# A change to a kernel

A Trainium2 kernel in Tile. Each change is traced through the code before it is run; then its result is given, and at the end why.

## The inputs

From the reference program:

~~~python
kernel_name = 'mk_adj_resnorm_d2_adj_512_871908'
def setup_inputs(seed: int = 0):
    np.random.seed(seed)
    _w = jnp.asarray
    def _rec_inputs():
        import jax
        import jax.numpy as jnp
        _gk = jax.random.key(seed)
        x = -0.001547 + 1.001 * jax.random.normal(jax.random.fold_in(_gk, 1), (128, 128, 512), jnp.float32)
        _a = jax.random.bernoulli(jax.random.fold_in(_gk, 2), 0.0625, (128, 128))
        _a = jnp.logical_or(_a, jnp.swapaxes(_a, -1, -2))
        _a = jnp.logical_or(_a, jnp.eye(128, dtype=bool))
        _af = _a.astype(jnp.float32)
        _af = _af * jax.random.uniform(jax.random.fold_in(_gk, 3), (128, 128), jnp.float32, 0.05, 0.237401)
        adj = _af
        return x, adj
    x, adj = _rec_inputs()
    def _L0_gnn_setup():
        import jax, jax.numpy as jnp
        import numpy as np
        key = jax.random.key(seed)
        k1, k2, k3, k4 = jax.random.split(key, 4)
        B, D, N = (4, 128, 512)
        scale = 1.0 / np.sqrt(2 * D)
        x = jax.random.normal(k1, (B, D, N), dtype=jnp.float32)
        W1 = jax.random.normal(k2, (D, D), dtype=jnp.float32) * scale
        W2 = jax.random.normal(k3, (D, D), dtype=jnp.float32) * scale
        b = jax.random.normal(k4, (D,), dtype=jnp.float32) * scale
        return {'x': x, 'W1': W1, 'W2': W2, 'b': b}
    _L0_gnn_all = _L0_gnn_setup()
    _L0_gnn_in = {k: v for k, v in _L0_gnn_all.items() if k in ('b', )}
    del _L0_gnn_all
    def _L1_gnn_setup():
        import jax, jax.numpy as jnp
        import numpy as np
        B, N, D, H = (16, 1025, 512, 8)
        LN_EPS = 1e-05
        def _make_mask(key, n):
            n_proto = n - 1
            adj = jax.random.bernoulli(key, 0.03, (n_proto, n_proto)).astype(jnp.float32)
            adj = jnp.clip(adj + adj.T + jnp.eye(n_proto, dtype=jnp.float32), 0.0, 1.0)
            mask = jnp.zeros((n, n), dtype=jnp.float32)
            mask = mask.at[0, :].set(1.0).at[:, 0].set(1.0)
            mask = mask.at[1:, 1:].set(adj)
            return mask
        key = jax.random.key(seed)
        ks = jax.random.split(key, 7)
        s = 1.0 / np.sqrt(D)
        return {'x': jax.random.normal(ks[0], (B, N, D), dtype=jnp.float32), 'w_qkv': jax.random.uniform(ks[1], (D, 3 * D), dtype=jnp.float32, minval=-s, maxval=s), 'w_proj': jax.random.uniform(ks[2], (D, D), dtype=jnp.float32, minval=-s, maxval=s), 'b_proj': jnp.zeros((D,), dtype=jnp.float32), 'ln_gamma': jnp.ones((D,), dtype=jnp.float32), 'ln_beta': jnp.zeros((D,), dtype=jnp.float32), 'attn_mask': _make_mask(ks[3], N)}
    _L1_gnn_all = _L1_gnn_setup()
    _L1_gnn_in = {k: v for k, v in _L1_gnn_all.items() if k in ('w_qkv', 'w_proj', 'b_proj', 'ln_gamma', 'ln_beta', )}
    del _L1_gnn_all
    return {
        "x": x,
        "adj": adj,
        "L0_gnn_b": _L0_gnn_in["b"],
        "L1_gnn_w_qkv": _L1_gnn_in["w_qkv"],
        "L1_gnn_w_proj": _L1_gnn_in["w_proj"],
        "L1_gnn_b_proj": _L1_gnn_in["b_proj"],
        "L1_gnn_ln_gamma": _L1_gnn_in["ln_gamma"],
        "L1_gnn_ln_beta": _L1_gnn_in["ln_beta"],
    }
~~~

## The kernel

This version passes the check below.

~~~python
from contextlib import ExitStack
import concourse.bass as bass
import concourse.tile as tile
from concourse import mybir
from concourse.masks import make_identity
from concourse._compat import with_exitstack
FP = mybir.dt.float32
FR = mybir.dt.float32r
I32 = mybir.dt.int32
AF = mybir.ActivationFunctionType
ALU = mybir.AluOpType
AX = mybir.AxisListType
H = 8
EPS = 1e-5
MASKED = -1e30
HIGH = -4096
HALF = 4096.0
@with_exitstack
def tile_adj_resnorm_d2(
    ctx: ExitStack,
    tc: tile.TileContext,
    x: bass.AP,
    adj: bass.AP,
    b0: bass.AP,
    w_qkv: bass.AP,
    w_proj: bass.AP,
    b_proj: bass.AP,
    ln_gamma: bass.AP,
    ln_beta: bass.AP,
    out: bass.AP,
):
    nc = tc.nc
    B, T, D = x.shape
    P = 128
    assert T == P and D == 512 and B % 4 == 0
    G = 4
    NG = B // G
    KC = D // P
    HD = D // H
    HP = H // 2
    scale = HD ** -0.5
    const = ctx.enter_context(tc.tile_pool(name="const", bufs=1))
    xpool = ctx.enter_context(tc.tile_pool(name="xpool", bufs=7))
    group = ctx.enter_context(tc.tile_pool(name="group", bufs=1))
    work = ctx.enter_context(tc.tile_pool(name="work", bufs=2))
    small = ctx.enter_context(tc.tile_pool(name="small", bufs=4))
    dram = ctx.enter_context(tc.tile_pool(name="dram", bufs=16, space=bass.MemoryType.DRAM))
    ps_1 = ctx.enter_context(tc.tile_pool(name="ps_1", bufs=4, space=bass.MemoryType.PSUM))
    ps_2 = ctx.enter_context(tc.tile_pool(name="ps_2", bufs=2, space=bass.MemoryType.PSUM))
    xs, x1s, rms, pa, mv0s, pts, hs, forms = {}, {}, {}, {}, {}, {}, {}, {}
    pps, qkTs, vs, pscs, es, ppts, eTs = {}, {}, {}, {}, {}, {}, {}
    pavs, oTs, xbs, pos, os, mv1s, norms = {}, {}, {}, {}, {}, {}, {}
    def load_x(b):
        xt = xpool.tile([P, D], FP, tag="xt", name=f"xt_{b}")
        nc.sync.dma_start(xt, x[b])
        xs[b] = xt
    adj_sb = const.tile([P, P], FP, name="adj_sb")
    nc.scalar.dma_start(adj_sb, adj)
    b0_sb = const.tile([P, 1], FP, name="b0_sb")
    nc.scalar.dma_start(b0_sb, b0.rearrange("(p o) -> p o", o=1))
    ident = const.tile([P, P], FP, name="ident")
    make_identity(nc, ident)
    adjT_ps = ps_1.tile([P, P], FP, tag="ps1", name="adjT_ps")
    nc.tensor.transpose(adjT_ps, adj_sb, ident)
    adjT = const.tile([P, P], FP, name="adjT")
    nc.vector.tensor_copy(adjT, adjT_ps)
    mask = const.tile([P, P], FP, name="mask")
    nc.vector.tensor_scalar(mask, adj_sb, 0.0, MASKED, op0=ALU.is_equal, op1=ALU.mult)
    mask_b = mask[:, None, :].to_broadcast([P, H, P])
    w_h = const.tile([P, KC, 3 * D], FR, name="w_h")
    w_l = const.tile([P, KC, 3 * D], FR, name="w_l")
    w_d = const.tile([P, KC, 3 * D], FR, name="w_d")
    raws = {}
    def part(c):
        if c < KC:
            return w_qkv[c * P : (c + 1) * P, 2 * D :], lambda w: w[:, c, 2 * D :]
        n, k = divmod(c - KC, 2)
        cs = slice(k * D + n * P, k * D + (n + 1) * P)
        return w_qkv[:, cs].rearrange("(c p) f -> p c f", p=P), lambda w: w[:, :, cs]
    def load_w(c):
        raws[c] = work.tile([P, D], FP, tag="o", bufs=5, name=f"wraw_{c}")
        src, _ = part(c)
        nc.sync.dma_start(raws[c] if c < KC else raws[c].rearrange("p (c f) -> p c f", c=KC), src)
    def split_w(c):
        dst = part(c)[1]
        shape = (lambda t: t) if c < KC else lambda t: t.rearrange("p (c f) -> p c f", c=KC)
        raw = raws.pop(c)
        wh = work.tile([P, D], FP, tag="xh", name=f"wh_{c}")
        nc.vector.tensor_scalar(wh.bitcast(I32), raw.bitcast(I32), HIGH, None, op0=ALU.bitwise_and)
        nc.scalar.copy(dst(w_h), shape(wh))
        nc.vector.tensor_tensor(raw, raw, wh, op=ALU.subtract)
        nc.scalar.activation(dst(w_l), shape(raw), AF.Copy, scale=HALF)
        nc.vector.scalar_tensor_tensor(
            dst(w_d), shape(wh), -1.0 / HALF, shape(raw), op0=ALU.mult, op1=ALU.add,
        )
    wproj_sb = const.tile([P, KC, D], FP, name="wproj_sb")
    def row(vec):
        return bass.AP(tensor=vec.tensor, offset=vec.offset, ap=[[0, P], [1, D]])
    bproj_sb = const.tile([P, D], FP, name="bproj_sb")
    gamma_sb = const.tile([P, D], FP, name="gamma_sb")
    mhalf = const.tile([P, G], FP, name="mhalf")
    nc.vector.memset(mhalf, -0.5)
    nc.scalar.activation(mhalf, mhalf, AF.Copy)
    def load_rest():
        nc.sync.dma_start(wproj_sb, w_proj.rearrange("(c p) f -> p c f", p=P))
        nc.sync.dma_start(bproj_sb, row(b_proj))
        nc.sync.dma_start(gamma_sb, row(ln_gamma))
    def norm_of(mv, n, name):
        ve = small.tile([P, n], FP, tag=f"ve{n}", name=f"ve_{name}")
        nc.gpsimd.tensor_scalar(ve, mv[:, :, 1], EPS, None, op0=ALU.add)
        r = small.tile([P, n], FP, tag=f"rstd{n}", name=f"rstd_{name}")
        nc.gpsimd.tensor_tensor(r, ve, mhalf[:, :n], op=ALU.pow)
        return r
    def shift_of(mv, r, n, name):
        nm = small.tile([P, n], FP, tag=f"nm{n}", name=f"nm_{name}")
        nc.gpsimd.tensor_scalar(nm, mv[:, :, 0], -1.0, None, op0=ALU.mult)
        nc.gpsimd.tensor_tensor(nm, nm, r, op=ALU.mult)
        return nm
    def stats(mv, src, name):
        st = small.tile([P, 6], FP, tag="bnst", name=f"st_{name}")
        nc.vector.bn_stats(st, src)
        nc.vector.bn_aggr(mv, st)
    def conv(b):
        g, i = divmod(b, G)
        if i == 0:
            rms[g] = small.tile([P, G], FP, tag="rm", name=f"rm_{g}")
        pa[b] = ps_1.tile([P, D], FP, tag="ps1", name=f"pa_{b}")
        nc.tensor.matmul(pa[b], adjT, xs[b], start=True, stop=True)
    def conv_max(b):
        g, i = divmod(b, G)
        nc.vector.tensor_reduce(rms[g][:, i : i + 1], pa.pop(b), AX.X, ALU.max)
    def relu_0(b, n):
        g, i = divmod(b, G)
        r = rms[g][:, i : i + n]
        nc.gpsimd.tensor_scalar(r, r, b0_sb, 0.0, op0=ALU.add, op1=ALU.max)
        if i == 0:
            mv0s[g] = small.tile([P, G, 2], FP, tag="mv0", name=f"mv0_{g}")
    def add_0(b):
        g, i = divmod(b, G)
        nc.scalar.activation(xs[b], xs[b], AF.Identity, bias=rms[g][:, i : i + 1])
    def stats_0(b):
        g, i = divmod(b, G)
        stats(mv0s[g][:, i, :], xs[b], f"0_{b}")
    def rstd_0(b, n):
        g, i = divmod(b, G)
        mv = mv0s[g][:, i : i + n, :]
        rstd = norm_of(mv, n, f"0_{b}")
        nm = shift_of(mv, rstd, n, f"0_{b}")
        for k in range(n):
            norms[b + k, 0] = rstd[:, k : k + 1], nm[:, k : k + 1]
    def norm_0(b):
        rstd, nm = norms.pop((b, 0))
        nc.scalar.activation(xs[b], xs[b], AF.Identity, bias=nm, scale=rstd)
    def keep_0(b):
        x1s[b] = dram.tile([P, D], FP, tag="x1", name=f"x1_{b}")
        nc.sync.dma_start(x1s[b], xs[b])
    def transpose_x(b):
        g, i = divmod(b, G)
        pts[b] = ps_1.tile([P, KC, P], FP, tag="ps1", name=f"ptx_{b}")
        xt = xs[b]
        for c in range(KC):
            nc.tensor.transpose(pts[b][:, c, :], xt[:, c * P : (c + 1) * P], ident)
    def split_x(b):
        g, i = divmod(b, G)
        if i == 0:
            forms[g] = [
                group.tile([P, KC, G, P], FR, tag=f"x{n}", name=f"x{n}_{g}") for n in "hld"
            ]
        fh, fl, fd = (f[:, :, i, :] for f in forms[g])
        pt = pts.pop(b)
        xh = work.tile([P, KC, P], FP, tag="xh", name=f"xh_{b}")
        nc.vector.tensor_scalar(xh.bitcast(I32), pt.bitcast(I32), HIGH, None, op0=ALU.bitwise_and)
        hs[b] = fh, xh
        nc.vector.tensor_tensor(fl, pt, xh, op=ALU.subtract)
        nc.vector.scalar_tensor_tensor(
            fd, fl.bitcast(FP), -HALF, xh, op0=ALU.mult, op1=ALU.add,
        )
    def split_high(b):
        nc.scalar.copy(*hs.pop(b))
    def product(key, two, terms):
        if two:
            pp = ps_2.tile([P, 2, D], FP, tag="ps2", name=f"pp_{key}")
            pm, pd = pp[:, 0, :], pp[:, 1, :]
        else:
            pm = ps_1.tile([P, D], FP, tag="ps1", name=f"pm_{key}")
            pd = ps_1.tile([P, D], FP, tag="ps1", name=f"pd_{key}")
        for kc in range(KC):
            h, l, _ = terms(kc)
            nc.tensor.matmul(pm, *h, start=(kc == 0), stop=False)
            nc.tensor.matmul(pm, *l, start=False, stop=(kc == KC - 1))
        for kc in range(KC):
            nc.tensor.matmul(pd, *terms(kc)[2], start=(kc == 0), stop=(kc == KC - 1))
        pps[key] = pm, pd
    def dense(g, j):
        parts = [*zip(forms[g], (w_h, w_l, w_d))]
        if j < G:
            product((g, j), j % 2 == 0, lambda kc: [(f[:, kc, j, :], w[:, kc, 2 * D :]) for f, w in parts])
            return
        c, k = divmod(j - G, 2)
        cs = slice(k * D + c * P, k * D + (c + 1) * P)
        product(
            (g, j), j % 2 == 0,
            lambda kc: [(w[:, kc, cs], f[:, kc].rearrange("p g t -> p (g t)")) for f, w in parts],
        )
    def dense_to(g, j):
        if g not in vs:
            vs[g] = group.tile([P, G, D], FP, tag="v", bufs=2, name=f"v_{g}")
            qkTs[g] = group.tile([P, 2 * KC, G, P], FP, tag="qkT", name=f"qkT_{g}")
        if j < G:
            return vs[g][:, j, :]
        c, k = divmod(j - G, 2)
        return qkTs[g][:, k * KC + c].rearrange("p g t -> p (g t)")
    def dense_main(g, j):
        nc.scalar.activation(dense_to(g, j), pps[g, j][0], AF.Copy, scale=1.0 + 1.0 / HALF)
    def dense_rest(g, j):
        dst = dense_to(g, j)
        nc.vector.tensor_tensor(dst, dst, pps.pop((g, j))[1], op=ALU.add)
    def scores(b):
        g, i = divmod(b, G)
        qkT = qkTs[g]
        pscs[b] = psc = ps_2.tile([P, 2, HP, P], FP, tag="ps2", name=f"psc_{b}")
        for hp in range(HP):
            for s in range(2):
                hs = slice(s * HD, (s + 1) * HD)
                nc.tensor.matmul(
                    psc[:, s, hp, :], qkT[hs, hp, i, :], qkT[hs, KC + hp, i, :],
                    start=True, stop=True,
                )
    def masked(b):
        e = work.tile([P, H, P], FP, tag="e", bufs=4, name=f"e_{b}")
        nc.vector.scalar_tensor_tensor(
            e, pscs.pop(b).rearrange("p s a m -> p (s a) m"), scale, mask_b,
            op0=ALU.mult, op1=ALU.add,
        )
        es[b] = e
    def row_max(b):
        nmax = small.tile([P, H], FP, tag="nmax", name=f"nmax_{b}")
        nc.vector.tensor_reduce(nmax, es[b], AX.X, ALU.max, negate=True)
        es[b] = es[b], nmax
    def exps(b):
        e, nmax = es[b]
        sums = small.tile([P, H], FP, tag="sums", name=f"sums_{b}")
        for j in range(H):
            nc.scalar.activation(
                e[:, j, :], e[:, j, :], AF.Exp, bias=nmax[:, j : j + 1],
                accum_out=sums[:, j : j + 1],
            )
        es[b] = e, sums
    def weights(b):
        e, sums = es[b]
        nc.vector.reciprocal(sums, sums)
        nc.vector.tensor_tensor(e, e, sums[:, :, None].to_broadcast([P, H, P]), op=ALU.mult)
    def transpose_e(b):
        e, _ = es.pop(b)
        ppts[b] = ps_2.tile([P, H, P], FP, tag="ps2", name=f"ppt_{b}")
        for j in range(H):
            nc.tensor.transpose(ppts[b][:, j, :], e[:, j, :], ident)
    def weights_T(b):
        eTs[b] = work.tile([P, H, P], FP, tag="eT", bufs=1, name=f"eT_{b}")
        nc.scalar.copy(eTs[b], ppts.pop(b))
    def attend(b):
        g, i = divmod(b, G)
        eT = eTs.pop(b)
        pavs[b] = ps_1.tile([P, HP, P], FP, tag="ps1", name=f"pav_{b}")
        for hp in range(HP):
            for s in range(2):
                h = 2 * hp + s
                nc.tensor.matmul(
                    pavs[b][s * HD : (s + 1) * HD, hp, :], vs[g][:, i, h * HD : (h + 1) * HD],
                    eT[:, s * HP + hp, :], start=True, stop=True,
                )
    def heads(b):
        oTs[b] = work.tile([P, HP, P], FP, tag="oT", name=f"oT_{b}")
        nc.scalar.copy(oTs[b], pavs.pop(b))
    def residual(b):
        xbs[b] = work.tile([P, D], FP, tag="xb", bufs=4, name=f"xb_{b}")
        nc.sync.dma_start(xbs[b], x1s.pop(b))
    def residual_beta(b):
        nc.gpsimd.dma_start(xbs[b], row(ln_beta), accum_op=ALU.add)
    def project(b):
        oT = oTs.pop(b)
        pos[b] = ps_1.tile([P, D], FP, tag="ps1", name=f"po_{b}")
        for c in range(KC):
            nc.tensor.matmul(
                pos[b], oT[:, c, :], wproj_sb[:, c, :], start=(c == 0), stop=(c == KC - 1),
            )
    def projected(b):
        os[b] = work.tile([P, D], FP, tag="o", bufs=5, name=f"o_{b}")
        nc.vector.tensor_tensor(os[b], pos.pop(b), bproj_sb, op=ALU.add)
        if b < B - G:
            nc.gpsimd.dma_start(xbs[b], os[b], accum_op=ALU.add)
    def stats_1(b):
        mv1s[b] = small.tile([P, 1, 2], FP, tag="mv1", name=f"mv1_{b}")
        stats(mv1s[b][:, 0, :], os[b], f"1_{b}")
        norms[b, 1] = norm_of(mv1s[b], 1, f"1_{b}")
    def norm_1(b):
        o = os[b]
        if b >= B - G:
            nc.vector.tensor_tensor(xbs[b], xbs[b], o, op=ALU.add)
        nc.vector.scalar_tensor_tensor(
            o, o, mv1s.pop(b)[:, 0, 0:1], gamma_sb, op0=ALU.subtract, op1=ALU.mult,
        )
        nc.vector.scalar_tensor_tensor(
            o, o, norms.pop((b, 1)), xbs.pop(b), op0=ALU.mult, op1=ALU.add,
        )
    def stats_2(b):
        mv = small.tile([P, 1, 2], FP, tag="mv2", name=f"mv2_{b}")
        stats(mv[:, 0, :], os[b], f"2_{b}")
        rstd = norm_of(mv, 1, f"2_{b}")
        norms[b, 2] = rstd, shift_of(mv, rstd, 1, f"2_{b}")
    def norm_2(b):
        o = os.pop(b)
        rstd, nm = norms.pop((b, 2))
        nc.scalar.activation(o, o, AF.Identity, bias=nm, scale=rstd)
        nc.sync.dma_start(out[b], o)
    plan = []
    def at(place, f, *a):
        plan.append((place, len(plan), f, a))
    CHUNK, DENSE, STEP = 2.8, 33.9, 7.85
    PERIOD = DENSE + G * STEP
    def normed(b, u, v, w, z):
        at(u, stats_1, b)
        at(v, norm_1, b)
        at(w, stats_2, b)
        at(z, norm_2, b)
    def attention(g, t, step):
        for i in range(G):
            u = t + step * i
            now, last, nxt, far = (
                (lambda place, f, *a, k=k: at(u + place, f, (g + k) * G + i, *a))
                if 0 <= g + k < NG else (lambda *a: None)
                for k in (0, -1, 1, 2)
            )
            back = 4.45 - step if i else 0.0
            last(back, transpose_e)
            last(back + 1.1, weights_T)
            now(1.4 if i else 2.3, scores)
            now(2.6 if i else 3.4, masked)
            now(3.5, row_max)
            now(6.3, exps)
            if g >= 0:
                nxt(2.5 if i else 1.0, transpose_x)
                nxt(3.0 if i else 1.5, split_x)
                nxt(4.6, split_high)
            if g >= 0:
                far(-20.0, load_x)
                far((1.3, 2.9, 2.9, 4.9)[i], conv)
                far((2.2, 3.8, 3.8, 5.8)[i], conv_max)
            last(3.5, attend)
            last(4.4, heads)
            last(5.4, project)
            last(8.8, projected)
            last(-12.0, residual)
            last(-8.0, residual_beta)
            if NG - 1 <= g:
                v = u + 8.9 if g == NG else u + 12.5 + 2.0 * i
                normed((g - 1) * G + i, v, v + 1.5, v + 3.1, v + (8.6 if g == NG else 5.6))
                now(10.0, weights)
    def dense_steps(g, js, t):
        for n, j in enumerate(js):
            u = t + CHUNK * n
            at(u, dense, g, j)
            at(u + 1.9, dense_main, g, j)
            at(u + CHUNK, dense_rest, g, j)
    def beside_dense(g, t):
        if g + 1 < NG:
            b = (g + 1) * G
            u = t if g else t + 19.5
            at(u - 1.0, relu_0, b, G)
            for i in range(G):
                at(u + 0.6 + 1.3 * i, add_0, b + i)
                at(u + 1.3 + 1.3 * i, stats_0, b + i)
            at(u + 6.5, rstd_0, b, G)
            for i in range(G):
                at(u + 9.0 + 1.0 * i, norm_0, b + i)
                at(u + 10.0 + 1.0 * i, keep_0, b + i)
        for i in range(G):
            if g > 0:
                at(t + 6.0 + 3.0 * i, weights, (g - 1) * G + i)
            if g > 1:
                u = t + (10.0 + 5.0 * i if g < NG - 1 else (4.0, 9.0, 14.0, 27.6)[i])
                normed((g - 2) * G + i, u, u + 2.0, u + 3.5, u + 6.0)
    for b in range(G):
        at(-20, load_x, b)
        u = -15 + 1.75 * b
        at(u, conv, b)
        at(u + 1.8, conv_max, b)
        at(u + 2.5, relu_0, b, 1)
        at(u + 2.9, add_0, b)
        at(u + 3.6, stats_0, b)
        at(u + 4.5, rstd_0, b, 1)
        at(u + 6.0, norm_0, b)
        at(u + 7.0, keep_0, b)
        at(u + 7.0, transpose_x, b)
        at(u + 8.2 + 0.7 * b, split_x, b)
        at(u + 8.9 + 0.7 * b, split_high, b)
        if b < 3:
            at(-16, load_x, G + b)
        else:
            at(2, load_x, G + b)
        at(11.1, conv, G + b)
        at(12 + b, conv_max, G + b)
    places = [-10.5, -8.9, -7.2, -4.9] + [5 + 3.0 * n for n in range(2 * KC)]
    for c, place in enumerate(places):
        at(places[c - 5] + 0.1 if c >= 5 else -19, load_w, c)
        at(place, split_w, c)
    at(places[-1], load_rest)
    for g in range(NG):
        t = PERIOD * g
        beside_dense(g, t)
        if g < NG - 1:
            dense_steps(g, range(3 * KC), t)
            attention(g, t + DENSE, STEP)
        else:
            dense_steps(g, range(G, 3 * KC), t)
            t += 2 * KC * CHUNK + 0.4
            attention(g, t, 6.6)
            t += G * 6.6
            dense_steps(g, range(G), t)
            attention(NG, t + G * CHUNK + 0.4, 5.6)
    def run(steps, engines):
        with tc.manual_schedule(engines=engines):
            for _, _, f, a in steps:
                f(*a)
    plan.sort(key=lambda p: p[:2])
    run([p for p in plan if p[0] < 0], None)
    run([p for p in plan if p[0] >= 0], {mybir.EngineType.PE, mybir.EngineType.Activation})
_INS = [
    "x", "adj", "L0_gnn_b", "L1_gnn_w_qkv", "L1_gnn_w_proj", "L1_gnn_b_proj",
    "L1_gnn_ln_gamma", "L1_gnn_ln_beta",
]
def kernel(**inputs):
    import numpy as _np
    import concourse.bacc as _bacc
    import concourse.tile as _tile
    from concourse.bass_utils import run_bass_kernel_spmd as _run
    nc = _bacc.Bacc("TRN2", target_bir_lowering=False, num_devices=1)
    arrays, args = {}, []
    for name in _INS:
        a = _np.ascontiguousarray(inputs[name])
        arrays[f"in_{name}_dram"] = a
        args.append(nc.dram_tensor(f"in_{name}_dram", a.shape, mybir.dt.from_np(a.dtype), kind="ExternalInput").ap())
    args.append(nc.dram_tensor("out_dram", inputs["x"].shape, FP, kind="ExternalOutput").ap())
    with _tile.TileContext(nc) as tc:
        tile_adj_resnorm_d2(tc, *args)
    r = _run(nc, [arrays], core_ids=[0])
    return r.results[0]["out_dram"]
~~~

## The check

Each version is built for the chip and then run in the instruction-level simulator with its race detector on. The run must end, and the outputs must be finite and agree with the reference within bounds. A version can fail by a data race, a semaphore race, a deadlock, NaN or inf, wrong values, a read of memory that it has not written, or a refusal by the build. The simulator fills memory that was never written with NaN and refuses most reads of bytes that still belong to an earlier tile. Tile gives a tile its slot at its first write; tiles of one tag take their slots in the order in which the code first writes them, while other ready work may be reordered; a deadlock over slots is found when the kernel is built.

## Change 1, to the kernel above

~~~diff
--- before.py
+++ after.py
@@ -40,21 +40,21 @@
     HP = H // 2
     scale = HD ** -0.5
     const = ctx.enter_context(tc.tile_pool(name="const", bufs=1))
-    xpool = ctx.enter_context(tc.tile_pool(name="xpool", bufs=7))
+    xpool = ctx.enter_context(tc.tile_pool(name="xpool", bufs=6))
     group = ctx.enter_context(tc.tile_pool(name="group", bufs=1))
     work = ctx.enter_context(tc.tile_pool(name="work", bufs=2))
     small = ctx.enter_context(tc.tile_pool(name="small", bufs=4))
     dram = ctx.enter_context(tc.tile_pool(name="dram", bufs=16, space=bass.MemoryType.DRAM))
     ps_1 = ctx.enter_context(tc.tile_pool(name="ps_1", bufs=4, space=bass.MemoryType.PSUM))
     ps_2 = ctx.enter_context(tc.tile_pool(name="ps_2", bufs=2, space=bass.MemoryType.PSUM))
-    xs, x1s, rms, pa, mv0s, pts, hs, forms = {}, {}, {}, {}, {}, {}, {}, {}
+    xs, x1s, rms, pa, mv0s, pts, hs = {}, {}, {}, {}, {}, {}, {}
     pps, qkTs, vs, pscs, es, ppts, eTs = {}, {}, {}, {}, {}, {}, {}
-    pavs, oTs, xbs, pos, os, mv1s, norms = {}, {}, {}, {}, {}, {}, {}
+    pavs, oTs, xbs, os, mv1s, norms = {}, {}, {}, {}, {}, {}
     def load_x(b):
         xt = xpool.tile([P, D], FP, tag="xt", name=f"xt_{b}")
         nc.sync.dma_start(xt, x[b])
         xs[b] = xt
-    adj_sb = const.tile([P, P], FP, name="adj_sb")
+    adj_sb = work.tile([P, D], FP, tag="xh", name="adj_sb")[:, :P]
     nc.scalar.dma_start(adj_sb, adj)
     b0_sb = const.tile([P, 1], FP, name="b0_sb")
     nc.scalar.dma_start(b0_sb, b0.rearrange("(p o) -> p o", o=1))
@@ -70,40 +70,46 @@
     w_h = const.tile([P, KC, 3 * D], FR, name="w_h")
     w_l = const.tile([P, KC, 3 * D], FR, name="w_l")
     w_d = const.tile([P, KC, 3 * D], FR, name="w_d")
+    p_h = const.tile([P, KC, D], FR, name="p_h")
+    p_l = const.tile([P, KC, D], FR, name="p_l")
+    p_d = const.tile([P, KC, D], FR, name="p_d")
+    qkv_forms, proj_forms = (w_h, w_l, w_d), (p_h, p_l, p_d)
     raws = {}
     def part(c):
         if c < KC:
-            return w_qkv[c * P : (c + 1) * P, 2 * D :], lambda w: w[:, c, 2 * D :]
+            return w_qkv[c * P : (c + 1) * P, 2 * D :], [w[:, c, 2 * D :] for w in qkv_forms]
+        if c >= 3 * KC:
+            c -= 3 * KC
+            return w_proj[c * P : (c + 1) * P, :], [w[:, c, :] for w in proj_forms]
         n, k = divmod(c - KC, 2)
         cs = slice(k * D + n * P, k * D + (n + 1) * P)
-        return w_qkv[:, cs].rearrange("(c p) f -> p c f", p=P), lambda w: w[:, :, cs]
+        return w_qkv[:, cs].rearrange("(c p) f -> p c f", p=P), [w[:, :, cs] for w in qkv_forms]
+    def shaped(c, t):
+        return t.rearrange("p (c f) -> p c f", c=KC) if KC <= c < 3 * KC else t
     def load_w(c):
-        raws[c] = work.tile([P, D], FP, tag="o", bufs=5, name=f"wraw_{c}")
-        src, _ = part(c)
-        nc.sync.dma_start(raws[c] if c < KC else raws[c].rearrange("p (c f) -> p c f", c=KC), src)
+        if c < 3 * KC:
+            raws[c] = work.tile([P, H * P], FP, tag="e", bufs=4, name=f"wraw_{c}")[:, :D]
+        else:
+            raws[c] = work.tile([P, D], FP, tag="o", bufs=4, name=f"wraw_{c}")
+        nc.sync.dma_start(shaped(c, raws[c]), part(c)[0])
     def split_w(c):
-        dst = part(c)[1]
-        shape = (lambda t: t) if c < KC else lambda t: t.rearrange("p (c f) -> p c f", c=KC)
+        _, (dst_h, dst_l, dst_d) = part(c)
         raw = raws.pop(c)
         wh = work.tile([P, D], FP, tag="xh", name=f"wh_{c}")
         nc.vector.tensor_scalar(wh.bitcast(I32), raw.bitcast(I32), HIGH, None, op0=ALU.bitwise_and)
-        nc.scalar.copy(dst(w_h), shape(wh))
+        nc.scalar.copy(dst_h, shaped(c, wh))
         nc.vector.tensor_tensor(raw, raw, wh, op=ALU.subtract)
-        nc.scalar.activation(dst(w_l), shape(raw), AF.Copy, scale=HALF)
+        nc.scalar.activation(dst_l, shaped(c, raw), AF.Copy, scale=HALF)
         nc.vector.scalar_tensor_tensor(
-            dst(w_d), shape(wh), -1.0 / HALF, shape(raw), op0=ALU.mult, op1=ALU.add,
-        )
-    wproj_sb = const.tile([P, KC, D], FP, name="wproj_sb")
+            dst_d, shaped(c, wh), -1.0 / HALF, shaped(c, raw), op0=ALU.mult, op1=ALU.add,
+        )
     def row(vec):
         return bass.AP(tensor=vec.tensor, offset=vec.offset, ap=[[0, P], [1, D]])
-    bproj_sb = const.tile([P, D], FP, name="bproj_sb")
     gamma_sb = const.tile([P, D], FP, name="gamma_sb")
     mhalf = const.tile([P, G], FP, name="mhalf")
     nc.vector.memset(mhalf, -0.5)
     nc.scalar.activation(mhalf, mhalf, AF.Copy)
-    def load_rest():
-        nc.sync.dma_start(wproj_sb, w_proj.rearrange("(c p) f -> p c f", p=P))
-        nc.sync.dma_start(bproj_sb, row(b_proj))
+    def load_gamma():
         nc.sync.dma_start(gamma_sb, row(ln_gamma))
     def norm_of(mv, n, name):
         ve = small.tile([P, n], FP, tag=f"ve{n}", name=f"ve_{name}")
@@ -160,23 +166,20 @@
         xt = xs[b]
         for c in range(KC):
             nc.tensor.transpose(pts[b][:, c, :], xt[:, c * P : (c + 1) * P], ident)
-    def split_x(b):
-        g, i = divmod(b, G)
-        if i == 0:
-            forms[g] = [
-                group.tile([P, KC, G, P], FR, tag=f"x{n}", name=f"x{n}_{g}") for n in "hld"
-            ]
-        fh, fl, fd = (f[:, :, i, :] for f in forms[g])
-        pt = pts.pop(b)
-        xh = work.tile([P, KC, P], FP, tag="xh", name=f"xh_{b}")
-        nc.vector.tensor_scalar(xh.bitcast(I32), pt.bitcast(I32), HIGH, None, op0=ALU.bitwise_and)
-        hs[b] = fh, xh
-        nc.vector.tensor_tensor(fl, pt, xh, op=ALU.subtract)
+    x_forms = [group.tile([P, KC, G, P], FR, name=f"x_{n}") for n in "hld"]
+    def split(key, src, dsts):
+        fh, fl, fd = dsts
+        xh = work.tile([P, KC, P], FP, tag="xh", name=f"xh_{key}")
+        nc.vector.tensor_scalar(xh.bitcast(I32), src.bitcast(I32), HIGH, None, op0=ALU.bitwise_and)
+        hs[key] = fh, xh
+        nc.vector.tensor_tensor(fl, src, xh, op=ALU.subtract)
         nc.vector.scalar_tensor_tensor(
             fd, fl.bitcast(FP), -HALF, xh, op0=ALU.mult, op1=ALU.add,
         )
-    def split_high(b):
-        nc.scalar.copy(*hs.pop(b))
+    def split_x(b):
+        split(b, pts.pop(b), [f[:, :, b % G, :] for f in x_forms])
+    def split_high(key):
+        nc.scalar.copy(*hs.pop(key))
     def product(key, two, terms):
         if two:
             pp = ps_2.tile([P, 2, D], FP, tag="ps2", name=f"pp_{key}")
@@ -192,7 +195,7 @@
             nc.tensor.matmul(pd, *terms(kc)[2], start=(kc == 0), stop=(kc == KC - 1))
         pps[key] = pm, pd
     def dense(g, j):
-        parts = [*zip(forms[g], (w_h, w_l, w_d))]
+        parts = [*zip(x_forms, qkv_forms)]
         if j < G:
             product((g, j), j % 2 == 0, lambda kc: [(f[:, kc, j, :], w[:, kc, 2 * D :]) for f, w in parts])
             return
@@ -203,11 +206,12 @@
             lambda kc: [(w[:, kc, cs], f[:, kc].rearrange("p g t -> p (g t)")) for f, w in parts],
         )
     def dense_to(g, j):
-        if g not in vs:
-            vs[g] = group.tile([P, G, D], FP, tag="v", bufs=2, name=f"v_{g}")
+        if j < G:
+            if (g, j) not in vs:
+                vs[g, j] = group.tile([P, D], FP, tag="v", bufs=5, name=f"v_{g}_{j}")
+            return vs[g, j]
+        if g not in qkTs:
             qkTs[g] = group.tile([P, 2 * KC, G, P], FP, tag="qkT", name=f"qkT_{g}")
-        if j < G:
-            return vs[g][:, j, :]
         c, k = divmod(j - G, 2)
         return qkTs[g][:, k * KC + c].rearrange("p g t -> p (g t)")
     def dense_main(g, j):
@@ -260,33 +264,43 @@
         nc.scalar.copy(eTs[b], ppts.pop(b))
     def attend(b):
         g, i = divmod(b, G)
-        eT = eTs.pop(b)
+        eT, v = eTs.pop(b), vs.pop((g, i))
         pavs[b] = ps_1.tile([P, HP, P], FP, tag="ps1", name=f"pav_{b}")
         for hp in range(HP):
             for s in range(2):
                 h = 2 * hp + s
                 nc.tensor.matmul(
-                    pavs[b][s * HD : (s + 1) * HD, hp, :], vs[g][:, i, h * HD : (h + 1) * HD],
+                    pavs[b][s * HD : (s + 1) * HD, hp, :], v[:, h * HD : (h + 1) * HD],
                     eT[:, s * HP + hp, :], start=True, stop=True,
                 )
     def heads(b):
-        oTs[b] = work.tile([P, HP, P], FP, tag="oT", name=f"oT_{b}")
-        nc.scalar.copy(oTs[b], pavs.pop(b))
+        oTs[b] = [work.tile([P, HP, P], FR, tag=f"o{n}", bufs=1, name=f"o{n}_{b}") for n in "hld"]
+        split(("o", b), pavs.pop(b), oTs[b])
     def residual(b):
-        xbs[b] = work.tile([P, D], FP, tag="xb", bufs=4, name=f"xb_{b}")
+        xbs[b] = work.tile([P, D], FP, tag="xb", bufs=3, name=f"xb_{b}")
         nc.sync.dma_start(xbs[b], x1s.pop(b))
     def residual_beta(b):
         nc.gpsimd.dma_start(xbs[b], row(ln_beta), accum_op=ALU.add)
     def project(b):
-        oT = oTs.pop(b)
-        pos[b] = ps_1.tile([P, D], FP, tag="ps1", name=f"po_{b}")
-        for c in range(KC):
-            nc.tensor.matmul(
-                pos[b], oT[:, c, :], wproj_sb[:, c, :], start=(c == 0), stop=(c == KC - 1),
+        parts = [*zip(oTs.pop(b), proj_forms)]
+        product(("o", b), True, lambda kc: [(f[:, kc, :], w[:, kc, :]) for f, w in parts])
+    def projected_main(b):
+        os[b] = work.tile([P, D], FP, tag="o", bufs=4, name=f"o_{b}")
+        if b < B - G:
+            nc.scalar.activation(os[b], pps["o", b][0], AF.Copy, scale=1.0 + 1.0 / HALF)
+        else:
+            nc.vector.scalar_tensor_tensor(
+                os[b], pps["o", b][0], 1.0 + 1.0 / HALF, xs["bias"], op0=ALU.mult, op1=ALU.add,
             )
-    def projected(b):
-        os[b] = work.tile([P, D], FP, tag="o", bufs=5, name=f"o_{b}")
-        nc.vector.tensor_tensor(os[b], pos.pop(b), bproj_sb, op=ALU.add)
+    def projected_rest(b):
+        nc.vector.tensor_tensor(os[b], os[b], pps.pop(("o", b))[1], op=ALU.add)
+    def bias(b):
+        if b < B - G:
+            nc.gpsimd.dma_start(os[b], row(b_proj), accum_op=ALU.add)
+    def load_bias():
+        xs["bias"] = xpool.tile([P, D], FP, tag="xt", name="bias")
+        nc.sync.dma_start(xs["bias"], row(b_proj))
+    def residual_o(b):
         if b < B - G:
             nc.gpsimd.dma_start(xbs[b], os[b], accum_op=ALU.add)
     def stats_1(b):
@@ -316,52 +330,65 @@
     plan = []
     def at(place, f, *a):
         plan.append((place, len(plan), f, a))
-    CHUNK, DENSE, STEP = 2.8, 33.9, 7.85
-    PERIOD = DENSE + G * STEP
+    CHUNK = 2.8
+    STARTS = [0.0, 7.3, 17.4, 27.5, 34.8]
+    DENSE = (2 * KC + 2) * CHUNK
+    PERIOD = DENSE + STARTS[-1]
     def normed(b, u, v, w, z):
+        at(u - 14.0, residual, b)
+        at(u - 10.0, residual_beta, b)
+        at(u - 4.0, residual_o, b)
         at(u, stats_1, b)
         at(v, norm_1, b)
         at(w, stats_2, b)
         at(z, norm_2, b)
-    def attention(g, t, step):
+    def projection(b, u):
+        at(u, project, b)
+        at(u + 1.9, projected_main, b)
+        at(u + 2.8, projected_rest, b)
+        at(u + 3.0, bias, b)
+    def attention(g, t, starts):
         for i in range(G):
-            u = t + step * i
+            u = t + starts[i]
             now, last, nxt, far = (
                 (lambda place, f, *a, k=k: at(u + place, f, (g + k) * G + i, *a))
                 if 0 <= g + k < NG else (lambda *a: None)
                 for k in (0, -1, 1, 2)
             )
-            back = 4.45 - step if i else 0.0
-            last(back, transpose_e)
-            last(back + 1.1, weights_T)
-            now(1.4 if i else 2.3, scores)
-            now(2.6 if i else 3.4, masked)
+            last(0.0, transpose_e)
+            last(1.0, weights_T)
+            now(0.95, scores)
+            now(2.1, masked)
             now(3.5, row_max)
             now(6.3, exps)
-            if g >= 0:
-                nxt(2.5 if i else 1.0, transpose_x)
-                nxt(3.0 if i else 1.5, split_x)
-                nxt(4.6, split_high)
-            if g >= 0:
-                far(-20.0, load_x)
-                far((1.3, 2.9, 2.9, 4.9)[i], conv)
-                far((2.2, 3.8, 3.8, 5.8)[i], conv_max)
-            last(3.5, attend)
-            last(4.4, heads)
-            last(5.4, project)
-            last(8.8, projected)
-            last(-12.0, residual)
-            last(-8.0, residual_beta)
+            nxt(2.0, transpose_x)
+            nxt(2.5, split_x)
+            nxt(3.3, split_high)
+            u += 2.5
+            if i and 0 < g:
+                projection((g - 1) * G + i - 1, u)
+                u += 2.8
+            last(0.0, attend)
+            last(1.0, heads)
+            last(1.7, lambda b: split_high(("o", b)))
+            u += 1.0
+            if 0 < g < NG - 1 and i < G - 1:
+                dense_step(g, i + 1, u)
+                u += 2.8
+            far(-20.0, load_x)
+            far(0.0, conv)
+            far(1.0, conv_max)
             if NG - 1 <= g:
                 v = u + 8.9 if g == NG else u + 12.5 + 2.0 * i
                 normed((g - 1) * G + i, v, v + 1.5, v + 3.1, v + (8.6 if g == NG else 5.6))
                 now(10.0, weights)
+    def dense_step(g, j, u):
+        at(u, dense, g, j)
+        at(u + 1.9, dense_main, g, j)
+        at(u + CHUNK, dense_rest, g, j)
     def dense_steps(g, js, t):
         for n, j in enumerate(js):
-            u = t + CHUNK * n
-            at(u, dense, g, j)
-            at(u + 1.9, dense_main, g, j)
-            at(u + CHUNK, dense_rest, g, j)
+            dense_step(g, j, t + CHUNK * n)
     def beside_dense(g, t):
         if g + 1 < NG:
             b = (g + 1) * G
@@ -394,30 +421,47 @@
         at(u + 7.0, transpose_x, b)
         at(u + 8.2 + 0.7 * b, split_x, b)
         at(u + 8.9 + 0.7 * b, split_high, b)
-        if b < 3:
+        if b < 2:
             at(-16, load_x, G + b)
         else:
             at(2, load_x, G + b)
         at(11.1, conv, G + b)
         at(12 + b, conv_max, G + b)
-    places = [-10.5, -8.9, -7.2, -4.9] + [5 + 3.0 * n for n in range(2 * KC)]
+    places = [-10.5, -8.9, -7.2, -4.9] + [5 + 3.0 * n for n in range(2 * KC)] + [45, 50, 55, 60]
     for c, place in enumerate(places):
         at(places[c - 5] + 0.1 if c >= 5 else -19, load_w, c)
         at(place, split_w, c)
-    at(places[-1], load_rest)
+    at(places[3 * KC - 1], load_gamma)
+    at(PERIOD * (NG - 1), load_bias)
+    t = 0.0
     for g in range(NG):
-        t = PERIOD * g
         beside_dense(g, t)
+        if g == 0:
+            dense_steps(g, range(3 * KC), t)
+            t += 3 * KC * CHUNK
+            attention(g, t, (0.0, 4.5, 9.0, 13.5))
+            t += 18.0
+            continue
+        chunks = [*range(G, 3 * KC)]
+        dense_steps(g, chunks[:1], t)
+        t += CHUNK
+        if g > 1:
+            projection((g - 1) * G - 1, t)
+            t += CHUNK
+        dense_steps(g, chunks[1:], t)
+        t += len(chunks[1:]) * CHUNK
         if g < NG - 1:
-            dense_steps(g, range(3 * KC), t)
-            attention(g, t + DENSE, STEP)
+            dense_step(g, 0, t)
+            t += CHUNK
+            attention(g, t, STARTS)
+            t += STARTS[-1]
         else:
-            dense_steps(g, range(G, 3 * KC), t)
-            t += 2 * KC * CHUNK + 0.4
-            attention(g, t, 6.6)
-            t += G * 6.6
+            attention(g, t, (0.0, 3.6, 10.0, 16.4))
+            t += 22.8
+            projection(g * G - 1, t + 2.8)
             dense_steps(g, range(G), t)
-            attention(NG, t + G * CHUNK + 0.4, 5.6)
+            attention(NG, t + (G + 1) * CHUNK + 0.4, (0.0, 3.0, 8.5, 14.0))
+            projection(B - 1, t + (G + 1) * CHUNK + 0.4 + 23.0)
     def run(steps, engines):
         with tc.manual_schedule(engines=engines):
             for _, _, f, a in steps:
~~~

### Trace

1. Hunks, in order.
- `xpool` goes from 7 to 6 slots; `adj_sb` moves to work tag "xh" (2 slots).
- `wproj_sb` and `bproj_sb` go; `p_h/p_l/p_d` come. `part` returns lists; wraw 0-11 use tag "e" (4), 12-15 tag "o" (now 4).
- `x_forms` is one persistent set of three tiles; `split` is shared by x and the head outputs.
- v becomes five one-image tiles; `heads` writes "oh/ol/od" (1 slot each); the projection is a `product` on ps_2. xb drops to 3 slots.
- The bias arrives by an accumulating DMA, or for the last group from `xs["bias"]` in xpool.
- Places change: `STARTS`, `attention` with a growing `u`, `projection`, `dense_step`, `load_bias`.

2. SBUF bytes per partition, small tiles rounded to 32.
- const: 3·512 + 3·24576 + 3·8192 + 2048 + 64 = 101952. xpool: 12288.
- group: 24576 + 10240 + 16384 = 51200.
- work: xh 4096, o 8192, e 16384, eT 4096, oh/ol/od 6144, xb 6144 = 45056.
- small: 13 tags · 4 · 32 = 1664.
- The sum is 212160 against about 212,800, so about 600 bytes remain. It fits on these figures. PSUM is 4 + 2·2 = 8 banks.

3. Does `adj_sb` in "xh" lose its bytes early? Its readers are the transpose and `mask`, both emitted before any `wh` or `xh` tile. `wh_1`, the third tile of the tag, waits for them. Closed.

4. wraw on "e" with 4 slots: wraw_4 is loaded at -19 and needs `split_w(0)` at -10.5; wraw_8 at -4.8 needs `split_w(4)` at 5. Could SP hold up its own release? `split_w(4)` needs wraw_4, already loaded, plus DVE and ACT work that does not depend on `keep_0(2)` or on a later load. conv(6) and conv(7) come at 11.1, after place 5. No cycle appears. e_0, at 35.7, needs wraw_8, split at 17.

5. Are `x_forms` overwritten before group g's v chunks read them? In a middle group, relative to the start of attention: split of index 1 at 9.8, index 2 at 19.9, index 3 at 30.0. `dense_step(g, i + 1, u)` falls at 3.5, 13.6 and 23.7. Each read precedes its overwrite, and chunk 0 runs before attention. The last group has no `nxt`. Closed.

6. v, five slots: v(g,1) is first written at 5.4 and reuses (g-1,0), attended at 2.5. v(g,0) reuses (g-2,3), attended in the previous attention. Closed. The oh/ol/od tiles are written by `heads` after the previous image's `projection`, which stands earlier in the same trip.

7. ps_2 in trip i=1: transpose_e 7.3, scores 8.25, weights_T 8.3, masked 9.4, project 9.8, dense j=2 at 13.6. Project reuses transpose_e's slot, dense reuses the scores slot, and both readers are already emitted. ps_1: pav1 at 12.6 reuses the dense-1 tile, released by `dense_rest` at 6.3. No slot cycle.

8. xpool with 6: load_x(10) at 26.1 needs tile 4, whose transpose is at 35.6. SP is outside the manual set from place 0, and conv(10) is at 46.1, later than 35.6. It waits, but without a cycle. The bias tile reuses image 122, transposed in attention(29).

9. Output side: residual(b) at u-14, beta at u-10, residual_o at u-4, `norm_1` at u+2. For i=3, residual at t+11 waits for `norm_1` of i=0 at t+12, which does not need it. In the last group, rest(127) at 25.8 precedes stats_1(127) at 29.2. The dictionaries line up, and image 3 of each group gets its projection one group later.

10. Row maxima. `conv_max` writes `rms[g][:, i : i + 1]`; `relu_0(b, G)` reads and rewrites `rms[g][:, i : i + n]`, all four columns. Is every column written before `relu_0`? Its place is unchanged: `at(u - 1.0, relu_0, b, G)` with u = t for g > 0.

11. attention(0), at t = 12·2.8 = 33.6, starts (0, 4.5, 9, 13.5). In `far` the place uses the current `u`, raised by 2.5 and 1.0. For images 8, 9, 10, 11:
- conv at 37.1, 41.6, 46.1, 50.6;
- conv_max at 38.1, 42.6, 47.1, 51.6.
Then `t += 18.0` gives 51.6, and `beside_dense(1, 51.6)` places `relu_0(8, 4)` at 50.6. That is a whole unit before conv_max(11), so rounding cannot swap the two.

12. Middle trip: for i=3, u = ta + 27.5 + 2.5 + 2.8 + 1.0 = ta + 33.8. conv_max is at ta + 34.8, the next t is ta + 34.8, and relu_0 is at ta + 33.8. The same inversion recurs up to the last group that is loaded. In the old code conv_max was at ta + 23.55 + 5.8 = 29.35 and relu_0 at ta + 31.4 - 1.0 = 30.4, so the order held. Group 1 is still sound: conv_max(7) is at 15, relu_0(4,4) at 18.5.

13. Consequence: `plan.sort` fixes the order of the calls, and dependencies are recorded in that order. `relu_0` on GpSimd depends on conv_max(8..10), and conv_max(11) is then ordered behind it. So rm_2 column 3 is read with no writer. rm_2 is the third tile of a four-slot tag, so its bytes are fresh and hold NaN; from rm_4 on the slot held an earlier tile. Does anything else write that column first? `conv` only creates the tile. Nothing does.

14. Afterwards conv_max(11) overwrites column 3 with the raw maximum, and add_0(11) at 56.1 uses it without `b0_sb` and without the clamp at 0. Image 11's values before `norm_0` would be off too, but later than the read.

15. Forecast: space, slots, x_forms reuse and the projection path come out sound. The certain fault is that `relu_0` for group 2 and later runs before the fourth `conv_max`. It meets unwritten bytes first, on every schedule; wrong values or a NaN on the way are the secondary readings of the same fault.

Verdict before the run: it reads memory that it has not written, or goes out of bounds (chance of passing: 4 in 100).

### Result

The version read memory that it had not written, or went out of bounds.

~~~text
RuntimeError: Attempt to read data for sbuf tensor rm_2_618 (id: 101) accessed memory that's partially uninitialized
~~~

## Trying a fix

Steps 10 to 13 found it: `rm_2` in the message is group 2's row-maximum tile, partially uninitialized because column 3 lacks its writer when `relu_0(8, 4)` is called at 50.6, before `conv_max(11)` at 51.6. The read must follow all four maxima and precede `add_0`.

~~~diff
--- before.py
+++ after.py
@@ -394,5 +394,5 @@
             b = (g + 1) * G
             u = t if g else t + 19.5
-            at(u - 1.0, relu_0, b, G)
+            at(u + 0.3, relu_0, b, G)
             for i in range(G):
                 at(u + 0.6 + 1.3 * i, add_0, b + i)
~~~

At u + 0.3, `relu_0` follows the last `conv_max`, placed at the trip's start t, by 0.3, beyond any rounding, and precedes the first `add_0` at u + 0.6. Every later group gets the same margins; group 1 stays sound at 19.8. No tile or byte is added. The main risk is a later fault, such as a race around the accumulating bias or wrong values in the new projection, that the early stop hid. Chance of passing: 83 in 100.

The patched version passed the check.

The run confirms that the moved line ends the unwritten read, and no later fault showed; the patched version was not run on a chip. The patch cures the fault: from group 2 on, `relu_0` now comes 0.3 after the fourth `conv_max` and 0.3 before the first `add_0`. It gives up only the earlier place of `relu_0`; nothing of the change is taken back, and no other place to mend shows.

## Why change 1 failed

`plan.sort` in the code fixes the order of the calls, and dependencies are recorded in that order, so a reader emitted before its writer is not made to wait for it. Before the change, from group 2 on, 1.05 units lay between the last `conv_max` of a group and its `relu_0`. On a chip (not run) image 11, and the fourth image of each later group, would get the raw maximum as its bias, but `norm_0` takes out again what `add_0` adds to a whole row.

The trace in hindsight. The trace's forecast was right. Steps 10 to 13 decided it, and their times recount exactly.

If a trip is one value of i, as in step 7, step 6 is false in "which stands earlier in the same trip": for i = 0 the previous projection stands in the dense block, after its first chunk. That is still earlier in the same pass of the loop over g.

Step 7 is false in "released by `dense_rest` at 6.3": four ps_1 tiles back from pav1 is `pm`, whose last reader is `dense_main` at 5.4.

Step 9 is false in "image 3 of each group gets its projection one group later" for the last two groups: images 123 and 127 are projected in the last pass of the loop over g, as the other images of their groups are.

The first run had already reached the simulator, so the spare bytes and the slot orders raised no refusal. The use of the raw maximum in step 14 was not reached there; the patched version removes its cause as well.

To carry over. When a change re-times a plan that is sorted by place, recompute the place of every writer of a tile's columns against each call that reads those columns, also where another block places that call. The last writer of a group and a reader placed with a negative offset are the first to look at.
